# A change to a kernel

A Trainium2 kernel in raw Bass. Each change is traced through the code before it is run; then its result is given, and at the end why.

## The inputs

From the reference program:

~~~python
kernel_name = 'mk_macaron_d1_jaxref_r8_19b785'
_drawn_inputs = setup_inputs
def setup_inputs(seed: int=0):
    np.random.seed(seed)
    _w = jnp.asarray
    def _L0_attn_setup():
        import jax, jax.numpy as jnp
        from jax import lax
        import numpy as np
        D_MODEL, D_INNER, D_STATE, D_CONV, DT_RANK = (128, 256, 16, 4, 64)
        B, L = (2, 128)
        key = jax.random.key(seed)
        ks = jax.random.split(key, 10)
        s = lambda *sh: 1.0 / np.sqrt(sh[0])
        return {'x': jax.random.normal(ks[0], (B, L, D_MODEL), jnp.float32), 'W_in': jax.random.normal(ks[1], (D_MODEL, 2 * D_INNER), jnp.float32) * s(D_MODEL), 'conv_w': jax.random.normal(ks[2], (D_INNER, D_CONV), jnp.float32) * s(D_CONV), 'conv_b': jax.random.normal(ks[3], (D_INNER,), jnp.float32) * 0.1, 'W_x': jax.random.normal(ks[4], (D_INNER, DT_RANK + 2 * D_STATE), jnp.float32) * s(D_INNER), 'W_dt': jax.random.normal(ks[5], (DT_RANK, D_INNER), jnp.float32) * s(DT_RANK), 'b_dt': jax.random.uniform(ks[6], (D_INNER,), jnp.float32, -4.0, -2.0), 'A_log': jnp.log(jnp.broadcast_to(jnp.arange(1, D_STATE + 1, dtype=jnp.float32), (D_INNER, D_STATE))), 'D_param': jnp.ones((D_INNER,), jnp.float32), 'W_out': jax.random.normal(ks[7], (D_INNER, D_MODEL), jnp.float32) * s(D_INNER)}
    _L0_attn_in = _L0_attn_setup()
    def _L0_ffn_setup():
        import jax, jax.numpy as jnp
        import numpy as np
        B, S, H = (2, 128, 128)
        E, F = (8, 512)
        GATE_TEMP = 0.1
        key = jax.random.key(seed)
        ks = jax.random.split(key, 6)
        s_h = 1.0 / np.sqrt(H)
        s_f = 1.0 / np.sqrt(F)
        return {'hidden_states': jax.random.normal(ks[0], (B, S, H), dtype=jnp.float32), 'w_router': jax.random.normal(ks[1], (H, E), dtype=jnp.float32) * s_h, 'w_gating': jax.random.normal(ks[2], (H, E), dtype=jnp.float32) * s_h, 'w_gate': jax.random.normal(ks[3], (E, H, F), dtype=jnp.float32) * s_h, 'w_up': jax.random.normal(ks[4], (E, H, F), dtype=jnp.float32) * s_h, 'w_down': jax.random.normal(ks[5], (E, F, H), dtype=jnp.float32) * s_f}
    _L0_ffn_in = _L0_ffn_setup()
    _d = {'L0_attn_x': _L0_attn_in['x'], 'L0_attn_W_in': _L0_attn_in['W_in'], 'L0_attn_conv_w': _L0_attn_in['conv_w'], 'L0_attn_conv_b': _L0_attn_in['conv_b'], 'L0_attn_W_x': _L0_attn_in['W_x'], 'L0_attn_W_dt': _L0_attn_in['W_dt'], 'L0_attn_b_dt': _L0_attn_in['b_dt'], 'L0_attn_A_log': _L0_attn_in['A_log'], 'L0_attn_D_param': _L0_attn_in['D_param'], 'L0_attn_W_out': _L0_attn_in['W_out'], 'L0_ffn_w_router': _L0_ffn_in['w_router'], 'L0_ffn_w_gating': _L0_ffn_in['w_gating'], 'L0_ffn_w_gate': _L0_ffn_in['w_gate'], 'L0_ffn_w_up': _L0_ffn_in['w_up'], 'L0_ffn_w_down': _L0_ffn_in['w_down']}
    _x0 = _d['L0_attn_x']
    _d['L0_attn_x'] = jax.random.normal(jax.random.fold_in(jax.random.key(seed), 1), (4, 1024, 128), dtype=_x0.dtype)
    del _x0
    return _d
def setup_inputs(seed=0):
    import zlib
    import numpy as np
    out = dict(_drawn_inputs(seed))
    spreads = {'L0_attn_D_param': (1.0, 0.2)}
    factors = {}
    for name, (base, spread) in spreads.items():
        noise = np.random.default_rng([zlib.crc32(name.encode()), seed]).standard_normal(out[name].shape)
        drawn = base * np.exp(spread * noise) if base else spread * noise
        out[name] = jnp.asarray(drawn.astype(out[name].dtype))
    for name, factor in factors.items():
        out[name] = (out[name] * factor).astype(out[name].dtype)
    return out
~~~

## The kernel

This version passes the check below. Parts that the changes do not touch are left out, as marked.

~~~python
from contextlib import ExitStack
import numpy as np
import concourse.bass as bass
from concourse import mybir
ALU = mybir.AluOpType
ACT = mybir.ActivationFunctionType
AX = mybir.AxisListType
F32 = mybir.dt.float32
F32R = mybir.dt.float32r
P = 128
T = 512
NT = 8
SUB = T // P
E = 8
FC = 4
SLOTS = E * FC
NS = 16
RT = 64
LAG = 2
AHEAD = 2
NH = LAG + AHEAD + 1
XR = 5
NA = 3
NG = AHEAD + 1
NB = 4 - NG
HR = 4
BR = 3
EPS_LN = 1e-5
EPS_CW = 1e-9
ORDER = [(0, 0), (0, 1), (0, 2), (0, 3), (1, 0), (0, 4), (1, 1), (0, 5), (1, 2), (0, 6), (1, 3), (0, 7), (1, 4), (1, 5), (1, 6), (1, 7)]
NPOS = len(ORDER)
ENDS = (0, NPOS - 1)
POSITION = {kt: p for p, kt in enumerate(ORDER)}
PREP = 8
LATER = 20
LOADR = 7
LATE = 26
LEAD = 2.0
LAST = 2
WARM = 5
CALM = 0.9
LATEST = 0.2
SIGNAL = {"pe": .14, "v": .12, "a": .15, "p": .1}
BURST = 2
def timetable():
    steps = []
    clock = {"pe": 0.0, "v": 0.0, "a": 0.0, "p": 0.0}
    free = [(0.0, b, None) for b in range(NB)]
    def step(*what, after=0.0, **work):
        steps.append(what)
        for e, c in work.items():
            clock[e] = max(clock[e], after) + c
            after = clock[e] + SIGNAL[e]
        return after
    def give(b, sem, value, at):
        free.append((at, b, (sem, value)))
        free.sort(key=lambda f: f[0])
    def until(at):
        while clock["pe"] < at:
            yield False
    def until_v(at):
        while max(clock["v"], clock["pe"]) < at:
            yield False
    def take():
        while not free or free[0][0] > clock["pe"]:
            yield False
        return free.pop(0)[1:]
    ln = {"lock": False}
    xn = {"by": None, "lock": False, "at": 0.0}
    x1, x2, ready, scanned = {}, {}, {}, {}
    prepared = set()
    norms = [0]
    def rows_of_x():
        while xn["lock"] or clock["pe"] < xn["at"]:
            yield False
        xn["lock"] = True
    def norm(b, what):
        while ln["lock"]:
            yield False
        ln["lock"] = True
        q = norms[0]
        norms[0] += 1
        yield from rows_of_x()
        yield from calm()
        if q == 0:
            at = step("ln_first", b, what, after=4.0, v=1.5, p=1.2)
            yield "first"
            at = step("ln_first_x", b, after=at, v=.7, a=.9)
        else:
            at = step("ln_sum", q, b, xn["by"], what, after=clock["pe"], a=1.6)
            yield True
            yield from calm()
            at = step("ln_square", q, b, after=at, a=1.6, p=2.0)
            yield from until(at + .3)
            at = step("ln_x", q, b, after=at, a=1.5)
        ln["lock"] = False
        yield from until(at + 0.7)
        bk = yield from take()
        at = step("ln_t", q, bk, pe=.6)
        xn.update(by=("m_tr", q + 1), lock=False)
        return q, bk[0], at
    def prep(p):
        kind, t = ORDER[p]
        q, b, at = yield from norm(t % XR, ("x", t) if kind == 0 else ("x2", t))
        at = step("p_xh", p, q, b, after=at, a=.52)
        far = step("p_xf", p, b, after=at, a=.52)
        yield from until_v(at + LATEST)
        at = step("p_xl", p, b, after=at, v=.61)
        give(b, "v_xl", p + 1, max(at, far))
        inputs.add(p)
        yield "inputs"
        yield from until(at)
        bk = yield from take()
        at = step("p_logits", p, bk, pe=1.5)
        yield "logits"
        yield from until_v(at)
        at = step("p_max", p, bk[0], after=at, v=.4)
        give(bk[0], "v_sub", p + 1, at)
        yield True
        yield from calm()
        at = step("p_exp", p, after=at, a=3.0)
        yield from until_v(at)
        at = step("p_norm", p, after=at, v=.4)
        yield True
        step("p_sum", p, v=.3)
        yield True
        step("p_cw", p, v=.35)
    def weigh(g):
        if g % E < E - 1 or g // E not in ENDS:
            return step("acc", g, after=clock["pe"] + SIGNAL["pe"], v=.61, p=.9) + (5.5 if g % E == E - 1 else 0.0)
        return step("acc", g, after=clock["pe"] + SIGNAL["pe"], v=.9)
    def tail(p):
        kind, t = ORDER[p]
        at = weigh(p * E + E - 1)
        if kind == 0:
            x1[t] = at
        else:
            yield from until(at)
            step("out", t)
    def before(t):
        haste.add("before")
        q, b, at = yield from norm(t % XR, ("x1", t))
        haste.clear()
        at = step("b_xn", t, q, b, after=at, a=.52)
        yield from until_v(at + LATEST)
        at = step("b_xl", t, q, b, after=at, v=.75)
        give(b, "v_rm", t + 1, at)
        yield from until(at)
        for j in range(2):
            bk = yield from take()
            win_at = step("b_in", t, j, bk, pe=.69, a=1.04)
            give(bk[0], "a_win", 4 * t + j + 1, win_at)
            yield True
        yield from until_v(win_at)
        step("b_halo", t, v=.2)
        for q in range(3):
            for j in range(2):
                at = step("b_conv", t, q, j, v=.67)
                if q != 1:
                    yield True
            if q < 2:
                bk = yield from take()
                give(bk[0], "a_win", 4 * t + q + 3, step("b_in", t, q + 2, bk, pe=.69, a=.52))
                yield True
        yield from until(at - .5)
        for j in range(2):
            at = step("b_silu", t, j, after=at, a=.62)
        yield True
        yield from until(at)
        yield from rows_of_x()
        bk = yield from take()
        at = step("b_x", t, bk, xn["by"], pe=1.75, a=.9)
        step("bc_store", t)
        xn.update(by=("c_bcd", 16 * (t + 1)), lock=False, at=at + 2.0)
        stored.add(t)
        yield from until_v(at + LATEST)
        at = step("b_dtl", t, bk[0], after=at, v=.61)
        give(bk[0], "v_bc", t + 1, at)
        yield from until(at)
        for j in range(2):
            bk = yield from take()
            at = step("b_dt", t, j, bk, pe=.47, a=1.1)
            give(bk[0], "a_relu", 2 * t + j + 1, at)
            yield True
        yield from calm()
        at = step("b_soft", t, after=at, a=4.5)
        yield True
        yield from until_v(at + LATEST)
        at = step("b_dx", t, after=at, v=2.4)
        dt_at[t] = at - 1.2
        decays()
        ready[t] = at
        yield from until_v(at)
        yield from calm()
        step("b_y", t, after=at, a=1.1)
        begun_y.add(t)
        yield True
    decayed, loaded = [0], [0]
    haste, inputs = set(), {0}
    stored, begun_y, put = set(), set(), {-2, -1}
    decay_at, dt_at, done = {}, {}, [0]
    y_at = [0.0, 0.0]
    def decays(must=False):
        m = decayed[0]
        if m < NT * NS and m // NS in dt_at and m + BURST <= done[0] + NA and (must or (
                dt_at[m // NS] < clock["pe"] + .5 and clock["a"] < clock["pe"] + CALM)):
            at = step("s_da", m, after=dt_at[m // NS], a=2.56 + 1.24 * BURST)
            for k in range(BURST):
                decay_at[m + k] = at
            decayed[0] = m + BURST
    def calm():
        while clock["a"] > clock["pe"] + CALM:
            yield False
    def bc_loads(upto):
        while loaded[0] < upto and loaded[0] // NS in stored:
            step("bc_load", loaded[0])
            loaded[0] += 1
    def scans(t):
        def enter(n):
            step("s_b", t, n, v=1.17)
        bc_loads(t * NS + BR)
        for n in range(2):
            enter(n)
            yield True
        for n in range(NS):
            m = t * NS + n
            if decayed[0] <= m:
                decays(must=True)
            for j in range(2):
                at = step("s_scan", t, n, j, after=decay_at[m], v=1.22)
                yield True
            done[0] = m + 1
            decays()
            while t not in begun_y:
                yield False
            at = step("s_hc", t, n, v=1.17)
            if t % 2 == 0 and n:
                step("s_car", t, n - 1, a=.2)
            bc_loads(m + 1 + BR)
            for j in range(2):
                if m < NT * NS - LAST:
                    clock["p"] = max(clock["p"], at, y_at[j]) + .9
                    y_at[j] = clock["p"] + 5.5
            passed[0] = n
            yield True
            if n + 2 < NS:
                enter(n + 2)
                yield True
        if t % 2 == 0:
            step("s_car", t, NS - 1, a=.2)
        scanned[t] = y_at[1]
    def closing(t):
        yield from until_v(scanned[t])
        at = step("s_yz", t, v=1.17 if t < NT - 1 else 3.5)
        yield True
        yield from until(at)
        bk = yield from take()
        at = step("s_out", t, bk, after=at, pe=1.78)
        put.add(t)
        yield from until_v(at)
        at = step("s_add", t, bk[0], after=at, v=.61)
        give(bk[0], "v_x2", t + 1, at)
        x2[t] = at
    def run(gen):
        for _ in gen:
            clock["pe"] += .2
    streams = {}
    begun = {"before": 0, "scans": 0, "closing": 0}
    def advance(k):
        if k not in streams:
            return None
        w = next(streams[k], "end")
        if w == "end":
            del streams[k]
        return w
    def mamba_streams():
        t = begun["closing"]
        if "closing" not in streams and t < NT and t in scanned:
            streams["closing"] = closing(t)
            begun["closing"] += 1
        t = begun["scans"]
        if "scans" not in streams and t < NT and t in ready and ready[t] < clock["pe"]:
            streams["scans"] = scans(t)
            begun["scans"] += 1
        t = begun["before"]
        if "before" not in streams and t < NT and t in x1 and t <= begun["scans"] and t - 2 in put:
            streams["before"] = before(t)
            begun["before"] += 1
    turn, passed = [0], [0]
    def side(but=None):
        mamba_streams()
        for k in ("tail", "prep", "closing"):
            while k != but and advance(k) is True:
                pass
        decays()
        turn[0] += 1
        if "scans" in streams and (haste or turn[0] % (3 if passed[0] < NS // 2 else 1) == 0):
            advance("before")
        fill(clock["pe"] + LEAD + 1.0)
    def fill(at):
        while clock["v"] + 1.0 < at:
            mamba_streams()
            if advance("scans") is not True and advance("before") is not True:
                break
    def finish(k, there=lambda: False):
        while k in streams and not there():
            advance(k)
            if k in streams and not there():
                side(k)
                clock["pe"] += .3
    opening = prep(0)
    while next(opening) != "first":
        clock["pe"] += .2
    step("w_split", 0, (0,), a=.6, v=.7)
    while next(opening) != "inputs":
        clock["pe"] += .2
    step("w_split", 0, (1,), a=.6, v=.7)
    sil_at, h_at = {}, {}
    for i in range(AHEAD):
        at = step("first_g", i, pe=.69)
        sil_at[i] = step("silu", i, after=at, a=.52)
    run(opening)
    total = NPOS * SLOTS
    nd = 0
    for i in range(total):
        p, r = divmod(i, SLOTS)
        if i + AHEAD < total:
            at = step("first_g", i + AHEAD, after=sil_at.get(i + AHEAD - NG, 0.0), pe=.69)
            sil_at[i + AHEAD] = step("silu", i + AHEAD, after=at, a=.52)
            side()
        fill(sil_at[i])
        at = step("first", i, after=h_at.get(i - 2, 0.0), pe=.69)
        clock["v"] = max(clock["v"], at, sil_at[i]) + .61
        h_at[i] = clock["v"] + SIGNAL["v"]
        side()
        if i >= LAG:
            step("down", i - LAG, after=h_at[i - LAG], pe=.9)
            nd += 1
            if nd % SLOTS == 0:
                streams["tail"] = tail(nd // SLOTS - 1)
            elif nd % FC == 0:
                if nd % SLOTS == FC:
                    finish("prep")
                weigh(nd // FC - 1)
        if p == 0:
            if r % 4 == 0 and r // 4 + 1 < E:
                step("w_split", r // 4 + 1, (0, 1), a=1.3, v=1.4)
                if r // 4 + 4 < E:
                    step("w_load", r // 4 + 4)
            if r == 6:
                step("small_load")
            if r % 2 and 25 <= r <= 29:
                step("set", (r - 25) // 2, v=1.4)
        if r == LOADR and p + 1 < NPOS and ORDER[p + 1][0] == 0 and ORDER[p + 1][1] >= XR:
            step("x_load", ORDER[p + 1][1])
        if p + 1 < NPOS and r >= (PREP if p != 1 else LATER) and p + 1 not in prepared:
            kind, t = ORDER[p + 1]
            if kind == 1 and r == LATE:
                while t not in x2:
                    side()
                    clock["pe"] += .3
            if kind == 0 or t in x2:
                prepared.add(p + 1)
                streams["prep"] = prep(p + 1)
        if r == SLOTS - 3:
            finish("prep", lambda: p + 1 in inputs)
        side()
    for i in range(nd, total):
        step("down", i, pe=.9)
    run(tail(NPOS - 1))
    return steps
class Waits:
    def __init__(self, engine):
        self.engine, self.passed = engine, {}
    def wait_ge(self, sem, value):
        if self.passed.get(id(sem), 0) < value:
            self.passed[id(sem)] = value
            self.engine.wait_ge(sem, value)
def macaron_program(nc, x, W_in, conv_w, conv_b, W_x, W_dt, b_dt, A_log, D_param, W_out,
                    w_router, w_gating, w_gate, w_up, w_down, const, out):
    xf = x.rearrange("b (t j p) d -> (b t) p j d", t=2, j=SUB)
    of = out.rearrange("b (t j p) d -> (b t) p j d", t=2, j=SUB)
    steps = timetable()
    with ExitStack() as ctx:
        def sb(name, shape, dt=F32):
            return ctx.enter_context(nc.sbuf_tensor(name, shape, dt))
        WG = sb("WG", [P, 2, E, T], F32R)
        WU = sb("WU", [P, 2, E, T], F32R)
        WD = sb("WD", [P, E, FC, P])
        WI = sb("WI", [P, 2, T], F32R)
        WX = sb("WX", [P, 2, 96])
        WT = sb("WT", [P, 2, 256], F32R)
        WO = sb("WO", [P, 2, P])
        WR = sb("WR", [P, 16])
        CON = sb("CON", [P, P])
        cw_t = sb("cw_t", [P, 2, 4])
        cb_t = sb("cb_t", [P, 2])
        bdt_t = sb("bdt_t", [P, 2])
        d_t = sb("d_t", [P, 2])
        aneg = sb("aneg", [P, 2, NS])
        XT = sb("XT", [P, XR, SUB, P])
        XN = sb("XN", [P, SUB, P])
        XF = sb("XF", [P, T])
        XH = sb("XH", [P, 2, 2, T], F32R)
        YE = sb("YE", [P, 2, SUB, P])
        HB = sb("HB", [P, NH, T])
        nm = sb("nm", [P, SUB])
        sums = sb("sums", [P, SUB])
        squares = sb("squares", [P, SUB])
        mean = sb("mean", [P, SUB])
        stats = sb("stats", [P, SUB, 6])
        mv = sb("mv", [P, SUB, 2])
        rs = sb("rs", [P, SUB])
        ve = sb("ve", [P, SUB])
        mhalf = sb("mhalf", [P, SUB])
        lg = sb("lg", [P, SUB, 3, E])
        mx = sb("mx", [P, SUB, 2])
        zz = sb("zz", [P, SUB, 3])
        CW = sb("CW", [P, 2, SUB, E])
        sm = sb("sm", [P, SUB])
        BCD = nc.dram_tensor("BCD", [2, 2, NS, T], F32).ap()
        RM = sb("RM", [P, 3, T], F32R)
        DTI = RM[:, 2, :]
        BC = XN[:, :, :].rearrange("p j d -> p (j d)")
        BCB = sb("BCB", [P, BR, 2, T])
        XS = sb("XS", [P, 2, 2, T + 4])
        HT = sb("HT", [P, 2, 3])
        SZ = sb("SZ", [P, 2, 2, T])
        Y = sb("Y", [P, 2, 2, T])
        DX = sb("DX", [P, 2, 2, T + 1])
        DA = sb("DA", [P, NA, 2, T + 1])
        HS = sb("HS", [P, HR, 2, T + 8])
        car = sb("car", [P, 2, NS])
        PS = ctx.enter_context(nc.psum_tensor("PS", [P, 8, T], F32))
        ident = CON[:, 0:P]
        ZERO = XF[:, :]
        S = {}
        for n in ("c_small c_con c_wr c_acc c_y0 c_y1 c_bcd o_x init w_hi w_lo dv "
                  "m_g m_u m_dn m_tr m_lg m_win m_wx m_wt m_wo "
                  "a_sil a_sum a_mean a_sq a_xn a_car a_xf a_xh a_exp a_neg a_rmh a_win a_tap a_yc a_dbl a_abs a_relu a_sexp a_soft a_yd a_da "
                  "v_h v_sub v_norm v_cw v_ye v_mset v_rm v_halo v_cv v_bc v_db v_sc v_hc v_yz v_x2 v_dt v_dx v_y v_xl v_ve v_nm v_xn "
                  "p_ve p_rs p_nm").split():
            S[n] = ctx.enter_context(nc.semaphore(n))
        for b in range(BR):
            S[f"c_bc{b}"] = ctx.enter_context(nc.semaphore(f"c_bc{b}"))
        for t in range(NT):
            S[f"c_x{t}"] = ctx.enter_context(nc.semaphore(f"c_x{t}"))
        for e in range(E):
            for k in "gud":
                S[f"c_w{k}{e}"] = ctx.enter_context(nc.semaphore(f"c_w{k}{e}"))
        NSMALL = 13
        def f32(ap):
            return ap.bitcast(F32)
        def bank(b):
            return PS[:, NG + 4 + b, :]
        stI = DA[:, 0, 0, 0:T]
        stT = DA[:, 0, 1, 192:448]
        def stage(e, k):
            return (HS[:, 0, k, 0:T], HS[:, 1, k, 0:T], HS[:, 2, k, 0:T], DX[:, 1, k, 0:T])[e % 4]
        def gate(i):
            return PS[:, i % NG, :]
        def up(i):
            return PS[:, NG + i % 2, :]
        def expert(g):
            return PS[:, NG + 2 + g % 2, :].rearrange("p (j d) -> p j d", j=SUB)
        def added(p, n):
            return p * E - (p > 0) + n
        def wait_position(eng, p):
            if p in ENDS:
                eng.wait_ge(S["v_ye"], (p + 1) * E)
            else:
                eng.wait_ge(S["c_acc"], 16 * added(p, E))
        def carried(m):
            t, n = divmod(m, NS)
            return t // 2 * NS + n + 1
        def wait_count(eng, at):
            if at is not None:
                eng.wait_ge(S[at[0]], at[1])
        def wait_x(eng, what):
            kind, t = what
            if kind == "x":
                eng.wait_ge(S[f"c_x{t}"], 16)
            elif kind == "x1":
                wait_position(eng, POSITION[0, t])
            else:
                eng.wait_ge(S["v_x2"], t + 1)
        block = ctx.enter_context(nc.Block())
        @block.sync
        def _(sy):
            wt = Waits(sy)
            def w_load(e):
                if e >= 4:
                    wt.wait_ge(S["w_lo"], 2 * (e - 4) + 1)
                sy.dma_start(stage(e, 0), w_gate[e]).then_inc(S[f"c_wg{e}"], 16)
                if e >= 4:
                    wt.wait_ge(S["w_lo"], 2 * (e - 4) + 2)
                sy.dma_start(stage(e, 1), w_up[e]).then_inc(S[f"c_wu{e}"], 16)
                sy.dma_start(WD[:, e, :, :], w_down[e].rearrange("(c p) n -> p c n", p=P)).then_inc(S[f"c_wd{e}"], 16)
            sy.dma_start(XT[:, 0, :, :], xf[0]).then_inc(S["c_x0"], 16)
            sy.dma_start(stage(0, 0), w_gate[0]).then_inc(S["c_wg0"], 16)
            sy.dma_start(CON[:, :], const).then_inc(S["c_con"], 16)
            sy.dma_start(stage(0, 1), w_up[0]).then_inc(S["c_wu0"], 16)
            sy.dma_start(WR[:, 0:E], w_router).then_inc(S["c_wr"], 16)
            sy.dma_start(WR[:, E:2 * E], w_gating).then_inc(S["c_wr"], 16)
            sy.dma_start(WD[:, 0, :, :], w_down[0].rearrange("(c p) n -> p c n", p=P)).then_inc(S["c_wd0"], 16)
            for e in range(4):
                if e:
                    w_load(e)
                sy.dma_start(XT[:, e + 1, :, :], xf[e + 1]).then_inc(S[f"c_x{e + 1}"], 16)
            nout = 0
            for s in steps:
                if s[0] == "w_load":
                    w_load(s[1])
                elif s[0] == "small_load":
                    for dst, src in ((stI, W_in), (WX[:, :, :], W_x.rearrange("(k p) n -> p k n", p=P)),
                                     (stT[0:RT, :], W_dt), (stT[RT:2 * RT, :], W_dt),
                                     (WO[:, :, :], W_out.rearrange("(k p) n -> p k n", p=P)),
                                     (cw_t[:, :, :], conv_w.rearrange("(k p) n -> p k n", p=P)),
                                     (aneg[:, :, :], A_log.rearrange("(k p) n -> p k n", p=P))):
                        sy.dma_start(dst, src).then_inc(S["c_small"], 16)
                    for dst, v in ((cb_t, conv_b), (bdt_t, b_dt), (d_t, D_param)):
                        for k in range(2):
                            sy.dma_start(dst[:, k:k + 1], v.rearrange("(k p o) -> k p o", p=P, o=1)[k]).then_inc(S["c_small"], 16)
                elif s[0] == "bc_store":
                    t = s[1]
                    if t >= 2:
                        wt.wait_ge(S["v_hc"], (t - 1) * NS)
                    wt.wait_ge(S["a_dbl"], 2 * t + 2)
                    sy.dma_start(BCD[t % 2].rearrange("k n l -> (k n) l"), BC[RT:96, :]).then_inc(S["c_bcd"], 16)
                elif s[0] == "bc_load":
                    m = s[1]
                    t, n = divmod(m, NS)
                    wt.wait_ge(S["c_bcd"], 16 * (t + 1))
                    if m >= BR:
                        wt.wait_ge(S["v_hc"], m - BR + 1)
                    sy.dma_start(BCB[:, m % BR, :, :], BCD[t % 2, :, n:n + 1, :].rearrange("k n l -> n k l").broadcast_to([P, 2, T])
                                 ).then_inc(S[f"c_bc{m % BR}"], 16)
                elif s[0] == "x_load":
                    t = s[1]
                    if t >= XR:
                        wt.wait_ge(S["o_x"], 16 * (t - XR + 1))
                    sy.dma_start(XT[:, t % XR, :, :], xf[t]).then_inc(S[f"c_x{t}"], 16)
                elif s[0] == "out":
                    t = s[1]
                    wait_position(wt, POSITION[1, t])
                    if nout:
                        wt.wait_ge(S["o_x"], 16 * nout)
                    sy.dma_start(of[t], XT[:, t % XR, :, :]).then_inc(S["o_x"], 16)
                    nout += 1
            wt.wait_ge(S["o_x"], 16 * nout)
        @block.tensor
        def _(pe):
            wt = Waits(pe)
            def three(o, w, m, low, sem):
                pe.matmul(o, w[0], m[0], start=True, stop=False)
                pe.matmul(o, w[1], m[0], start=False, stop=False)
                wt.wait_ge(S[low[0]], low[1])
                pe.matmul(o, w[0], m[1], start=False, stop=True).then_inc(S[sem], 1)
            def zeros(n):
                for _ in range(n):
                    pe.matmul(bank(0), ZERO[:, 0:P], ZERO[:, :], start=True, stop=True)
            wt.wait_ge(S["init"], 1)
            zeros(WARM)
            for s in steps:
                k = s[0]
                if k == "ln_t":
                    _, q, (b, at) = s
                    wait_count(wt, at)
                    wt.wait_ge(S["a_xn"], q + 1)
                    wt.wait_ge(S["c_con"], 16)
                    for j in range(SUB):
                        if q == 0 and j == 2:
                            wt.wait_ge(S["v_xn"], 1)
                        z = pe.transpose(bank(b)[:, j * P:(j + 1) * P], XN[:, j, :], ident)
                    z.then_inc(S["m_tr"], 1)
                elif k == "p_logits":
                    _, p, (b, at) = s
                    wait_count(wt, at)
                    wt.wait_ge(S["a_xf"], p + 1)
                    wt.wait_ge(S["c_wr"], 32)
                    for j in range(SUB):
                        z = pe.matmul(bank(b)[:, j * 16:j * 16 + 16], XF[:, j * P:(j + 1) * P], WR[:, :],
                                      start=True, stop=True)
                    z.then_inc(S["m_lg"], 1)
                elif k == "first_g":
                    i = s[1]
                    p, r = divmod(i, SLOTS)
                    e, c = divmod(r, FC)
                    wt.wait_ge(S["w_lo"], 2 * e + 1)
                    wt.wait_ge(S["a_xh"], p + 1)
                    if i >= NG:
                        wt.wait_ge(S["a_sil"], i - NG + 1)
                    cols = slice(c * P, (c + 1) * P)
                    three(gate(i), (WG[:, 0, e, cols], WG[:, 1, e, cols]), (XH[:, p % 2, 0, :], XH[:, p % 2, 1, :]),
                          ("v_xl", p + 1), "m_g")
                elif k == "first":
                    i = s[1]
                    p, r = divmod(i, SLOTS)
                    e, c = divmod(r, FC)
                    wt.wait_ge(S["w_lo"], 2 * e + 2)
                    wt.wait_ge(S["a_xh"], p + 1)
                    if i >= 2:
                        wt.wait_ge(S["v_h"], i - 1)
                    cols = slice(c * P, (c + 1) * P)
                    three(up(i), (WU[:, 0, e, cols], WU[:, 1, e, cols]), (XH[:, p % 2, 0, :], XH[:, p % 2, 1, :]),
                          ("v_xl", p + 1), "m_u")
                elif k == "down":
                    i = s[1]
                    p, r = divmod(i, SLOTS)
                    e, c = divmod(r, FC)
                    g = p * E + e
                    if c == 0 and g >= 2:
                        wt.wait_ge(S["v_ye"], g - 1)
                    wt.wait_ge(S[f"c_wd{e}"], 16)
                    wt.wait_ge(S["v_h"], i + 1)
                    for j in range(SUB):
                        z = pe.matmul(expert(g)[:, j, :], HB[:, i % NH, j * P:(j + 1) * P], WD[:, e, c, :],
                                      start=c == 0 and j == 0, stop=c == FC - 1 and j == SUB - 1)
                    z.then_inc(S["m_dn"], 1)
                elif k == "b_in":
                    _, t, j, (b, at) = s
                    wait_count(wt, at)
                    wt.wait_ge(S["a_rmh"], t + 1)
                    wt.wait_ge(S["v_mset"], 1)
                    cols = slice(j * P, (j + 1) * P)
                    three(bank(b), (WI[:, 0, cols], WI[:, 1, cols]), (RM[:, 0, :], RM[:, 1, :]), ("v_rm", t + 1), "m_win")
                elif k == "b_x":
                    _, t, (b, at), by = s
                    wait_count(wt, at)
                    wt.wait_ge(S["a_yc"], 2 * t + 2)
                    for j in range(2):
                        z = pe.matmul(bank(b)[0:96, :], WX[:, j, :], Y[:, t % 2, j, :], start=j == 0, stop=j == 1)
                    z.then_inc(S["m_wx"], 1)
                elif k == "b_dt":
                    _, t, j, (b, at) = s
                    wait_count(wt, at)
                    wt.wait_ge(S["a_dbl"], 2 * t + 1)
                    wt.wait_ge(S["v_bc"], t + 1)
                    pe.matmul(bank(b), WT[:, 0, j * P:(j + 1) * P], DTI, start=True, stop=False)
                    pe.matmul(bank(b), WT[:, 1, j * P:(j + 1) * P], DTI, start=False, stop=True).then_inc(S["m_wt"], 1)
                elif k == "s_out":
                    _, t, (b, at) = s
                    wait_count(wt, at)
                    wt.wait_ge(S["v_yz"], t + 1)
                    for j in range(SUB):
                        for c in range(2):
                            z = pe.matmul(bank(b)[:, j * P:(j + 1) * P], Y[:, t % 2, c, j * P:(j + 1) * P], WO[:, c, :],
                                          start=c == 0, stop=c == 1)
                    z.then_inc(S["m_wo"], 1)
        @block.vector
        def _(v):
            wt = Waits(v)
            v.memset(ZERO[:, :], 0.0).then_inc(S["init"], 1)
            v.memset(mhalf[:, :], -0.5).then_inc(S["init"], 1)
            v.memset(DA[:, :, :, T], 1.0).then_inc(S["init"], 1)
            v.memset(DX[:, :, :, T], 0.0).then_inc(S["init"], 1)
            dv = 0
            def own(z):
                nonlocal dv
                z.then_inc(S["dv"], 1)
                dv += 1
            for s in steps:
                k = s[0]
                if k == "ln_first":
                    _, b, what = s
                    wait_x(wt, what)
                    for j in range(SUB):
                        z = v.bn_stats(stats[:, j, :], XT[:, b, j, :])
                    own(z)
                    wt.wait_ge(S["dv"], dv)
                    for j in range(SUB):
                        z = v.bn_aggr(mv[:, j, :], stats[:, j, :])
                    own(z)
                    wt.wait_ge(S["dv"], dv)
                    v.tensor_scalar(ve[:, :], mv[:, :, 1], EPS_LN, None, ALU.add).then_inc(S["v_ve"], 1)
                elif k == "ln_first_x":
                    b = s[1]
                    wt.wait_ge(S["p_rs"], 1)
                    v.scalar_tensor_tensor(out=nm[:, :], in0=mv[:, :, 0], scalar=-1.0, in1=rs[:, :], op0=ALU.mult,
                                           op1=ALU.mult).then_inc(S["v_nm"], 1)
                    wt.wait_ge(S["v_nm"], 1)
                    for j in range(2, SUB):
                        z = v.tensor_scalar(XN[:, j, :], XT[:, b, j, :], rs[:, j:j + 1], nm[:, j:j + 1], ALU.mult, ALU.add)
                    z.then_inc(S["v_xn"], 1)
                elif k == "p_max":
                    _, p, b = s
                    l4 = bank(b)[:, 0:SUB * 16].rearrange("p (j g e) -> p j g e", j=SUB, g=2)
                    wt.wait_ge(S["m_lg"], p + 1)
                    own(v.tensor_reduce(mx[:, :, :], l4, AX.X, ALU.max))
# ... lines 690 to 711 left out
                elif k == "acc":
# ... lines 713 to 716 left out
                    if e == E - 1 and p in ENDS:
                        wt.wait_ge(S["c_acc"], 16 * added(p, E - 1))
                        for j in range(SUB):
                            X = XT[:, ORDER[p][1] % XR, j, :]
# ... lines 721 to 723 left out
                    else:
                        n = added(p, e)
                        if n >= 2:
                            wt.wait_ge(S["c_acc"], 16 * (n - 1))
                        v.tensor_tensor(YE[:, n % 2, :, :], expert(g), CW[:, p % 2, :, e].unsqueeze(2).broadcast_to([P, SUB, P]),
                                        ALU.mult).then_inc(S["v_ye"], 1)
                elif k == "first":
                    i = s[1]
                    H = HB[:, i % NH, :]
# ... lines 733 to 735 left out
                elif k == "w_split":
                    e = s[1]
                    for kk in s[2]:
                        W = (WG, WU)[kk]
# ... lines 740 to 753 left out
                elif k == "b_xl":
# ... lines 755 to 757 left out
                    wt.wait_ge(S["m_tr"], q + 1)
                    v.tensor_tensor(RM[:, 1, :], bank(b), f32(RM[:, 0, :]), ALU.subtract).then_inc(S["v_rm"], 1)
                    if t >= 2:
                        wt.wait_ge(S["a_da"], (t - 1) * NS)
# ... lines 762 to 780 left out
                elif k == "p_xl":
                    _, p, b = s
                    wt.wait_ge(S["a_xf"], p + 1)
                    if p >= 2:
                        wt.wait_ge(S["m_u"], (p - 1) * SLOTS)
                    v.tensor_tensor(XH[:, p % 2, 1, :], bank(b), f32(XH[:, p % 2, 0, :]), ALU.subtract).then_inc(S["v_xl"], 1)
                elif k == "b_dx":
                    t = s[1]
# ... lines 789 to 795 left out
                elif k == "b_dtl":
                    _, t, b = s
                    wt.wait_ge(S["a_dbl"], 2 * t + 2)
                    v.tensor_tensor(DTI[RT:2 * RT, :], bank(b)[0:RT, :], f32(DTI[0:RT, :]), ALU.subtract).then_inc(S["v_bc"], 1)
                elif k == "s_b":
                    _, t, n = s
# ... lines 802 to 813 left out
                elif k == "s_scan":
# ... lines 815 to 821 left out
                    H = HS[:, m % HR, j, 0:w]
                    v.tensor_tensor_scan(H, DA[:, m % NA, j, 0:w], H, car[:, j, n:n + 1] if t % 2 else 0.0,
                                         ALU.mult, ALU.add).then_inc(S["v_sc"], 1)
                elif k == "s_hc":
                    _, t, n = s
                    m = t * NS + n
                    H = HS[:, m % HR, :, 0:T]
# ... lines 829 to 845 left out
                elif k == "s_add":
                    _, t, b = s
                    X = XT[:, t % XR, :, :].rearrange("p j d -> p (j d)")
                    wt.wait_ge(S["m_wo"], t + 1)
                    v.tensor_tensor(X, X, bank(b), ALU.add).then_inc(S["v_x2"], 1)
        @block.scalar
        def _(a):
            wt = Waits(a)
            for s in steps:
                k = s[0]
                if k == "w_split":
                    e = s[1]
                    for kk in s[2]:
                        W = (WG, WU)[kk]
# ... lines 860 to 888 left out
                elif k == "p_xf":
                    _, p, b = s
                    if p:
                        wt.wait_ge(S["m_lg"], p)
                    a.activation(XF[:, :], bank(b), ACT.Copy).then_inc(S["a_xf"], 1)
                elif k == "p_xh":
                    _, p, q, b = s
                    wt.wait_ge(S["m_tr"], q + 1)
                    if p >= 2:
                        wt.wait_ge(S["m_u"], (p - 1) * SLOTS)
                    a.activation(XH[:, p % 2, 0, :], bank(b), ACT.Copy).then_inc(S["a_xh"], 1)
                elif k == "p_exp":
                    p = s[1]
# ... lines 902 to 904 left out
                elif k == "silu":
# ... lines 906 to 908 left out
                    wt.wait_ge(S["m_g"], i + 1)
                    a.activation(HB[:, i % NH, :], gate(i), ACT.Silu).then_inc(S["a_sil"], 1)
                elif k == "set" and s[1] == 2:
                    wt.wait_ge(S["c_small"], 16 * NSMALL)
                    a.activation(aneg[:, :, :], aneg[:, :, :], ACT.Exp).then_inc(S["a_neg"], 1)
                elif k == "b_xn":
                    _, t, q, b = s
                    wt.wait_ge(S["m_tr"], q + 1)
                    wt.wait_ge(S["m_win"], 4 * t)
                    a.activation(RM[:, 0, :], bank(b), ACT.Copy).then_inc(S["a_rmh"], 1)
                elif k == "b_in":
                    _, t, j, (b, at) = s
                    wt.wait_ge(S["m_win"], 4 * t + j + 1)
                    if j < 2:
# ... lines 923 to 925 left out
                        wt.wait_ge(S["v_mset"], 1)
                        a.activation(Y[:, t % 2, j, :], bank(b), ACT.Identity, scale=cw_t[:, j, 3:4]).then_inc(S["a_tap"], 1)
                        a.activation(XS[:, t % 2, j, 3:3 + T], bank(b), ACT.Copy).then_inc(S["a_win"], 1)
                    else:
                        if t >= 2:
                            wt.wait_ge(S["v_yz"], t - 1)
                        a.activation(SZ[:, t % 2, j - 2, :], bank(b), ACT.Silu).then_inc(S["a_win"], 1)
                elif k == "b_silu":
                    _, t, j = s
# ... lines 935 to 937 left out
                elif k == "b_x":
# ... lines 939 to 941 left out
                    wait_count(wt, by)
                    a.activation(DTI[0:RT, :], bank(b)[0:RT, :], ACT.Copy).then_inc(S["a_dbl"], 1)
                    a.activation(BC[64:96, :], bank(b)[64:96, :], ACT.Copy).then_inc(S["a_dbl"], 1)
                elif k == "b_dt":
                    _, t, j, (b, at) = s
                    wt.wait_ge(S["m_wt"], 2 * t + j + 1)
                    wt.wait_ge(S["v_cv"], 6 * t + 6)
                    if t >= 2:
                        wt.wait_ge(S["v_db"], (t - 1) * NS)
                    a.activation(DX[:, t % 2, j, 0:T], bank(b), ACT.Abs, bias=bdt_t[:, j:j + 1]).then_inc(S["a_abs"], 1)
                    a.activation(XS[:, t % 2, j, 3:3 + T], bank(b), ACT.Relu, bias=bdt_t[:, j:j + 1]).then_inc(S["a_relu"], 1)
                elif k == "b_soft":
                    t = s[1]
# ... lines 955 to 983 left out
        def _(gp):
            wt = Waits(gp)
            for s in steps:
# ... lines 987 to 1000 left out
                elif k == "acc":
# ... lines 1002 to 1007 left out
                    if n:
                        wt.wait_ge(S["c_acc"], 16 * n)
                    gp.dma_start(XT[:, ORDER[p][1] % XR, :, :], YE[:, n % 2, :, :], accum_op=ALU.add).then_inc(S["c_acc"], 16)
                elif k == "s_hc":
                    _, t, n = s
# ... lines 1013 to 1022 left out
_INS = ['L0_attn_x', 'L0_attn_W_in', 'L0_attn_conv_w', 'L0_attn_conv_b', 'L0_attn_W_x', 'L0_attn_W_dt', 'L0_attn_b_dt',
        'L0_attn_A_log', 'L0_attn_D_param', 'L0_attn_W_out', 'L0_ffn_w_router', 'L0_ffn_w_gating', 'L0_ffn_w_gate',
        'L0_ffn_w_up', 'L0_ffn_w_down']
def _constants():
    return np.eye(P, dtype=np.float32)
def kernel(**inputs):
# ... lines 1029 to 1032 left out
    for name in _INS:
        a = np.ascontiguousarray(inputs[name])
        arrays[f"in_{name}_dram"] = a
        args.append(nc.dram_tensor(f"in_{name}_dram", a.shape, mybir.dt.from_np(a.dtype), kind="ExternalInput").ap())
    c = _constants()
    arrays["in_const_dram"] = c
    args.append(nc.dram_tensor("in_const_dram", c.shape, F32, kind="ExternalInput").ap())
    args.append(nc.dram_tensor("out_0_dram", (4, 1024, P), F32, kind="ExternalOutput").ap())
# ... lines 1041 to 1044 left out
~~~

## The check

Each version is built for the chip and then run in the instruction-level simulator with its race detector on. The run must end, and the outputs must be finite and agree with the reference within bounds. A version can fail by a data race, a semaphore race, a deadlock, NaN or inf, wrong values, a read of memory that it has not written, or a refusal by the build. The simulator fills memory that was never written with NaN and refuses most reads of bytes that still belong to an earlier tile.

## Change 1, to the kernel above

~~~diff
--- before.py
+++ after.py
@@ -38,6 +38,7 @@
 LEAD = 2.0
 LAST = 2
 WARM = 5
+FIRST = 2.0
 CALM = 0.9
 LATEST = 0.2
 SIGNAL = {"pe": .14, "v": .12, "a": .15, "p": .1}
@@ -117,6 +118,8 @@
         at = step("p_max", p, bk[0], after=at, v=.4)
         give(bk[0], "v_sub", p + 1, at)
         yield True
+        if p == 0:
+            yield from until(at + FIRST)
         yield from calm()
         at = step("p_exp", p, after=at, a=3.0)
         yield from until_v(at)
@@ -319,7 +322,7 @@
     for i in range(AHEAD):
         at = step("first_g", i, pe=.69)
         sil_at[i] = step("silu", i, after=at, a=.52)
-    run(opening)
+    streams["prep"] = opening
     total = NPOS * SLOTS
     nd = 0
     for i in range(total):
@@ -433,7 +436,7 @@
         car = sb("car", [P, 2, NS])
         PS = ctx.enter_context(nc.psum_tensor("PS", [P, 8, T], F32))
         ident = CON[:, 0:P]
-        ZERO = XF[:, :]
+        ZERO = YE[:, 0, :, :].rearrange("p j d -> p (j d)")
         S = {}
         for n in ("c_small c_con c_wr c_acc c_y0 c_y1 c_bcd o_x init w_hi w_lo dv "
                   "m_g m_u m_dn m_tr m_lg m_win m_wx m_wt m_wo "
@@ -558,7 +561,7 @@
                 pe.matmul(o, w[0], m[1], start=False, stop=True).then_inc(S[sem], 1)
             def zeros(n):
                 for _ in range(n):
-                    pe.matmul(bank(0), ZERO[:, 0:P], ZERO[:, :], start=True, stop=True)
+                    pe.matmul(gate(NG - 1), ZERO[:, 0:P], ZERO[:, :], start=True, stop=True)
             wt.wait_ge(S["init"], 1)
             zeros(WARM)
             for s in steps:
@@ -573,6 +576,8 @@
                             wt.wait_ge(S["v_xn"], 1)
                         z = pe.transpose(bank(b)[:, j * P:(j + 1) * P], XN[:, j, :], ident)
                     z.then_inc(S["m_tr"], 1)
+                    if q == 0:
+                        zeros(1)
                 elif k == "p_logits":
                     _, p, (b, at) = s
                     wait_count(wt, at)
~~~

### Trace

1. Hunks in order.
   - (a) New constant `FIRST = 2.0`.
   - (b) In `prep`, for p == 0, `until(at + FIRST)` comes before the `p_exp` step. It touches only model time and list position.
   - (c) `run(opening)` becomes `streams["prep"] = opening`. The rest of prep(0) (`p_logits`, `p_max`, `p_exp`, `p_norm`, `p_sum`, `p_cw`) is interleaved with the main loop.
   - (d) `ZERO` moves from XF to `YE[:, 0]`, viewed as [128, 512] F32.
   - (e) `zeros` writes `gate(NG - 1)` instead of `bank(0)`.
   - (f) After the q == 0 transposes, PE runs `zeros(1)`.

2. PSUM map. NG = 3 and NB = 1, so gates are banks 0-2, `up` is 3-4, `expert` is 5-6 and `bank(0)` is 7. The dummy matmuls now write bank 2. Could another engine be in bank 2 then? Its first reader is silu 2, which waits `m_g` >= 3. That count comes from `first_g` 2, later in PE's own stream. The Trainium skill's TensorE page says matmuls start and complete in program order, so the zeros have landed by then. `first_g` 2 opens with `start=True`, so the zeros are overwritten. After the `m_tr` increment ACT and VectorE read bank 7, not bank 2. No bank is shared.

3. Is every `zeros` call before `first_g` 2? The five warm-ups precede the step loop. The extra one sits in `ln_t` with q == 0, and only prep(0) gets that number, because it takes `norms[0]` first. That step is emitted before "inputs", and the `first_g` 0 and 1 steps follow "inputs". The order holds.

4. Operand legality. YE is `[P, 2, SUB, P]` F32. `YE[:, 0, :, :]` is 4 x 128 contiguous elements, so "p j d -> p (j d)" gives 512 and `ZERO[:, 0:P]` gives 128. Both matmul operands are fp32 SBUF, and the output is 512 fp32, exactly one bank. `then_inc` is called on z, bound to the last transpose; `zeros` has its own scope and does not disturb it.

5. Who writes YE[:, 0] before PE reads it? `v.memset(ZERO[:, :], 0.0).then_inc(S["init"], 1)` is VectorE's first instruction, and PE waits `init` >= 1. One producing engine increments `init`, and the memset of ZERO is its first increment. The read is initialized and ordered.

6. Who overwrites YE[:, 0] while PE may still read it? The first writer shown is acc for g = 0: added(0, 0) = 0, so n % 2 = 0. It reads `expert(0)`, filled by down 0..3, each of which increments `m_dn`. Its own wait lies in lines 713-716, left out, but `expert(g)` needs that count in any case. Down 3 is behind every zeros matmul in PE order, so that wait covers both the PE reads and, through `init`, the memset. Other uses of YE in left-out lines cannot be examined.

7. XF loses its memset. Are all its bytes written before a read? `p_xf` copies all 512 columns and raises `a_xf`; `p_logits` waits `a_xf` >= p + 1. In the printed lines nothing reads XF sooner. The old memset-to-activation dependence disappears along with the memset.

8. Is the resumed generator finished before its results are needed? Trip i = 0 emits `first_g` 2, `side`, `first` 0, `side`, then w_split 1. Trip i = 2 emits down 0. Trip i = 5 emits down 3, so nd = 4, and 4 % 32 == FC calls `finish("prep")` before `weigh(0)`. Hence `p_cw` for p = 0 precedes acc 0 in VectorE's list. Inside `finish`, pe grows by .3 per turn, so `until(at + FIRST)`, `calm` and `until_v` all end.

9. Can `streams["prep"]` be overwritten while live? prep(1) is started at r >= 8, and the opening ended at i = 5. No.

10. Could the new interleaving deadlock? Every engine walks the same `steps`, so a cycle needs a wait on a later step.
    - `p_logits` waits `v_xl` 1, `a_xf` 1 and `c_wr` 32, all from earlier steps or initial DMAs.
    - `p_max` waits `m_lg` 1.
    - `first_g` 3 waits `a_sil` 1, and silu 0 was emitted before it.
    - `first` 2 waits `v_h` 1, from `first` 0.
    - silu 5 reuses HB slot 0 at trip 3, with down 0 emitted at trip 2.
    - The single bank 7 passes `v_xl` 1 to `p_logits`, then `v_sub` 1 to ln_t q = 1.

    All of these point backwards.

11. A middle and a last trip. Later preps already ran interleaved, with the same waits. At p = 6, r = 7, x_load 5 waits `o_x` 16; out(0) belongs to position 4, well before. At p = 15 no prep remains. A shift in `clock` reorders steps, but the printed semaphore waits use step numbers, not times.

12. Weighing. No fault is established. The riskiest new access is PE reading YE[:, 0] as zeros while acc 0 later writes it; it is closed by the `init` wait before, and by `m_dn` from down 3 after. What remains is unseen uses of XF or YE and the reshuffled schedule. The forecast is a pass.

Verdict before the run: it passes the check (chance of passing: 87 in 100).

### Result

The version passed the check. It also gave the right result on a Trainium2 chip.

## Why change 1 passed

A near version failed with a data race:

~~~text
RaceCondition: Single-core race (core 0)
WRITE(XF) without proper synchronization with prior op READ(XF) which is PE instruction #10, but this WRITE is only synchronized with PE instructions through #9.
Prior Instruction I-424 :  PE Matmult out=[dt.float32@PS_set+1024:[[4096, 128], [1, 512]]] in=[dt.float32@XF_set:[[512, 128], [1, 512]], dt.float32@XF_set:[[512, 128], [1, 128]]] start_tensor_calc=True stop_tensor_calc=True tile_size=(128, 128) tile_position=(0, 0) 
Current Instruction I-11166 : ACT Activation out=[dt.float32@XF_set:[[512, 128], [1, 512]]] in=[dt.float32@PS_set+3584:[[4096, 128], [1, 512]], 0, 1, 0] func=ActivationFunctionType.Copy  update:S[a_xf]++1
~~~

From that version to this one:

~~~diff
--- before.py
+++ after.py
@@ -39,4 +39,5 @@
 LAST = 2
 WARM = 5
+FIRST = 2.0
 CALM = 0.9
 LATEST = 0.2
@@ -118,4 +119,6 @@
         give(bk[0], "v_sub", p + 1, at)
         yield True
+        if p == 0:
+            yield from until(at + FIRST)
         yield from calm()
         at = step("p_exp", p, after=at, a=3.0)
@@ -320,5 +323,5 @@
         at = step("first_g", i, pe=.69)
         sil_at[i] = step("silu", i, after=at, a=.52)
-    run(opening)
+    streams["prep"] = opening
     total = NPOS * SLOTS
     nd = 0
@@ -434,5 +437,5 @@
         PS = ctx.enter_context(nc.psum_tensor("PS", [P, 8, T], F32))
         ident = CON[:, 0:P]
-        ZERO = XF[:, :]
+        ZERO = YE[:, 0, :, :].rearrange("p j d -> p (j d)")
         S = {}
         for n in ("c_small c_con c_wr c_acc c_y0 c_y1 c_bcd o_x init w_hi w_lo dv "
~~~

The easiest place to break was the extra `zeros(1)` in `ln_t`, which stands after `z.then_inc(S["m_tr"], 1)`. A wait on `m_tr` therefore covers five warm-up matmuls and four transposes, nine PE instructions, but not the tenth.

The near version still had `ZERO = XF[:, :]`, so that tenth instruction read XF. For p = 0, `p_xf` skips `wait_ge(S["m_lg"], p)`. Of PE's semaphores, ACT has by then passed only `m_tr` >= 1, waited in `p_xh`, before it writes all of XF. The message matches: READ(XF) by PE instruction #10, written by an ACT Activation that updates `a_xf` and is synchronized through #9.

`ZERO = YE[:, 0, :, :].rearrange("p j d -> p (j d)")` takes the dummy operand out of XF. After the opening memset, the first printed writer of those bytes is acc for g = 0, whose `YE[:, n % 2, :, :]` has n = 0. It consumes `expert(0)`, finished by down 3, whose `m_dn` increment follows every `zeros` matmul in PE order. Its own wait is in lines left out, but the race detector accepted this version. The rule comes from the code and the message: a semaphore raised by a matmul or transpose covers the PE instructions that precede its increment, not what is issued after it.

The trace in hindsight. Step 6 decided it: it asked who next overwrites the dummy operand's bytes and found down 3's `m_dn` behind every `zeros` matmul. It rested on a wait in left-out lines, as it said. Step 7 also rested on printed lines only, for XF's readers. The pass settles both doubts, unseen uses of XF or YE and the reshuffled schedule, for the simulator; the chip run gave the right result too.

The trace placed the extra matmul after the q == 0 transposes, in steps 1(f) and 3, but did not say that `m_tr` fails to cover it, which is the near version's fault; its order through `m_dn` does not depend on that. Recounted: trip 5 gives nd = 4, silu 5 uses HB slot 0, and x_load 5 waits 16.

To carry over. When an instruction is added after the one that carries a semaphore increment, find the next writer of each buffer it reads and check that this writer is ordered behind it, by a wait on a later compute increment of the same engine (its own wait or one passed on through another engine) or by a drain, not by a wait on the one before it.
